# A change to a kernel

A Trainium2 kernel in Tile for eight cores. Each change is traced through the code before it is run; then its result is given, and at the end why.

## The inputs

From the reference program:

~~~python
kernel_name = 'mk_prb_d1_jaxref_r4_b4ee80'
~~~

The reference program's inputs, by name, type and shape, before any split over the cores:

~~~text
L0_attn_x: bfloat16 [2, 2048, 256]
L0_attn_Wq: bfloat16 [256, 256]
L0_attn_Wk: bfloat16 [256, 256]
L0_attn_Wv: bfloat16 [256, 256]
L0_attn_Wo: bfloat16 [256, 256]
L0_attn_bo: bfloat16 [256]
L0_ffn_router_w: bfloat16 [8, 256]
L0_ffn_expert_w1: bfloat16 [8, 1024, 256]
L0_ffn_expert_w2: bfloat16 [8, 256, 1024]
~~~

## The kernel

This version passes the check below.

~~~python
import numpy as np
import ml_dtypes
import concourse.bass as bass
from concourse import mybir
from concourse.libnrt import PhysicalAddress, get_dma_mask_from_physical, logical_to_physical_core_id
BF = mybir.dt.bfloat16
F32 = mybir.dt.float32
U32 = mybir.dt.uint32
AF = mybir.ActivationFunctionType
OP = mybir.AluOpType
AX = mybir.AxisListType
ET = mybir.EngineType
NEG = -1e30
G8 = [list(range(8))]
def input_shard_spec():
    return {}
def pick(mask, used, n):
    out = 0
    for b in range(16):
        if (mask >> b) & 1 and not (used >> b) & 1:
            out |= 1 << b
            n -= 1
            if n == 0:
                return out
    raise AssertionError("not enough DMA engines")
def peers(arm):
    base = arm.logical - arm.logical % 8
    ph = [logical_to_physical_core_id(base + r, arm.node_id_4, trn_type="TRN2") for r in range(8)]
    masks = [get_dma_mask_from_physical(arm.pa.phys, p) for p in ph]
    return arm.logical % 8, [PhysicalAddress.from_phys(p) for p in ph], masks
def plan(masks, ranks, n):
    used, res = 0, {}
    for r in sorted(ranks, key=lambda r: bin(masks[r]).count("1")):
        res[r] = pick(masks[r], used, n)
        used |= res[r]
    return res
def const_bf():
    p = np.arange(128)
    c = {}
    c["ident"] = np.eye(128)
    c["tri"] = (p[:, None] < p[None, :]) * 1.0
    c["ones"] = np.ones((128, 128))
    c["ngti"] = (p[:, None] >= p[None, :]) * -1.0
    c["Pd"] = np.eye(128) - 1 / 256
    c["Po"] = np.full((128, 128), -1 / 256)
    cmN = np.where(p[None, :] > p[:, None], NEG, 0.0)
    c["cmN"] = cmN
    c["bdm"] = (p[:, None] // 16 == p[None, :] // 16) * 1.0
    lm = np.zeros((128, 4, 9))
    for t in range(4):
        for u in range(9):
            lm[:, t, u] = (2 * t + p // 64 < u)
    c["Lm"] = lm.reshape(128, 36)
    c["iotaA"] = np.tile(np.arange(1, 193), (128, 1))
    c["iotaB"] = np.tile(np.concatenate([np.arange(1, 129), np.arange(192, 128, -1)]), (128, 1))
    c["iotaM"] = np.tile(np.concatenate([np.arange(129, 193), np.arange(1, 129)]), (128, 1))
    off, o = {}, 0
    for k, v in c.items():
        off[k] = (o, o + v.shape[1])
        o += v.shape[1]
    return np.concatenate(list(c.values()), 1).astype(ml_dtypes.bfloat16), off
def const_pid():
    p = np.arange(128)
    t = np.zeros((8, 128, 24), np.float32)
    for r in range(8):
        t[r, :, 0] = 192 - p % 64 if r % 2 else 129 + p % 64
        t[r, :, 1] = NEG if r % 4 == 0 else 0.0
        t[r, :, 2 + 4 + (r ^ 1) % 4] = 1.0
        t[r, :, 10:14] = np.arange(4)[None] < r % 4
        t[r, :, 14] = p + 1
        t[r, :, 15:23] = np.arange(8)[None]
    return t
def kernel(tc, ins, outs):
    nc = tc.nc
    V, S, PE, GP, SY = nc.vector, nc.scalar, nc.tensor, nc.gpsimd, nc.sync
    out = outs[0].ap().flatten_outer_dims()
    x = ins["L0_attn_x"].ap().flatten_outer_dims().rearrange("(n p) d -> p n d", p=128)
    cb, off = const_bf()
    cb_d = nc.inline_tensor(cb)
    cp_d = nc.inline_tensor(const_pid())
    import contextlib
    with contextlib.ExitStack() as es:
        sb = es.enter_context(tc.tile_pool(name="sb", bufs=1))
        ps = es.enter_context(tc.tile_pool(name="ps", bufs=2, space=bass.MemoryType.PSUM))
        dr = es.enter_context(tc.tile_pool(name="dr", bufs=1, space=bass.MemoryType.DRAM))
        rm = sb.tile([128, 8, 20], F32, name="rm")
        ma = sb.tile([128, 4, 34], F32, name="ma")
        ymO = sb.tile([128, 4, 256], BF, name="ymO")
        ymS = sb.tile([128, 4, 256], BF, name="ymS")
        ydO = sb.tile([128, 2, 256], BF, name="ydO")
        ydS = sb.tile([128, 2, 256], BF, name="ydS")
        full = sb.tile([128, 8, 4, 256], BF, name="full")
        NS = 18
        cc = es.enter_context(tc.collective(replica_groups=G8, shared_outs=[rm[:], ma[:], ymO[:], ymS[:], ydO[:], ydS[:], full[:]], sems=NS))
        def H():
            return ps.tile([128, 2, 512], F32, name="h", tag="h", bufs=2)
        def Gb(dt=F32, tag="g"):
            return ps.tile([128, 512 if dt == F32 else 1024], dt, name="g" if dt == F32 else "gb", tag=tag, bufs=2)
        sched = es.enter_context(tc.manual_schedule())
        pid = SY.partition_id()
        C = sb.tile([128, cb.shape[1]], BF, name="C")
        ce = off["ngti"][1]
        S.dma_start(out=C[:, 0:ce], in_=cb_d[:, 0:ce])
        xo = sb.tile([128, 5, 256], BF, name="xo")
        SY.dma_start(out=xo[:, 1:5], in_=x[:, bass.ds(pid * 4, 4), :])
        rn = sb.tile([8, 256], BF, name="rn")
        SY.dma_start(out=rn[:], in_=ins["L0_ffn_router_w"][:, :])
        SY.dma_start(out=xo[:, 0:1], in_=x[:, bass.ds((pid * 4 + 31) % 32, 1), :])
        cp = sb.tile([128, 24], F32, name="cp")
        SY.dma_start(out=cp[:], in_=cp_d[bass.ds(pid, 1)].rearrange("o p f -> p (o f)"))
        def c(k):
            a, b = off[k]
            return C[:, a:b]
        ident = c("ident")
        bdm = c("bdm")
        wr = sb.tile([128, 2, 3, 256], BF, name="wr")
        for i, k in enumerate(("Wq", "Wk", "Wv")):
            S.dma_start(out=wr[:, :, i, :], in_=ins["L0_attn_" + k].ap().rearrange("(k p) c -> p k c", p=128))
        S.preload_act_table_set("natural_log_exp_and_others")
        w1n = sb.tile([128, 8, 256], BF, name="w1n")
        SY.dma_start(out=w1n[:], in_=ins["L0_ffn_expert_w1"][bass.ds(pid, 1)].rearrange("o (c p) d -> p (o c) d", p=128))
        SY.dma_start(out=C[:, ce:], in_=cb_d[:, ce:])
        dofs = (pid // 4) * 16
        xf = sb.tile([128, 32, 256], BF, name="xf")
        def load_xf(i):
            o = (16 - dofs if i < 2 else dofs) + (i % 2) * 8
            SY.dma_start(out=xf[:, i * 8:(i + 1) * 8], in_=x[:, bass.ds(o, 8), :])
        load_xf(0)
        w2n = sb.tile([128, 2, 1024], BF, name="w2n")
        SY.dma_start(out=w2n[:], in_=ins["L0_ffn_expert_w2"][bass.ds(pid, 1)].rearrange("o (c p) f -> p (o c) f", p=128))
        load_xf(1)
        load_xf(2)
        load_xf(3)
        Wo = ins["L0_attn_Wo"].ap()
        woA = sb.tile([128, 256], BF, name="woA")
        woL = sb.tile([128, 256], BF, name="woL")
        SY.dma_start(out=woA[:], in_=Wo[64:192, :])
        SY.dma_start(out=woL[0:64], in_=Wo[0:64, :])
        SY.dma_start(out=woL[64:128], in_=Wo[192:256, :])
        bo = sb.tile([1, 256], BF, name="bo")
        SY.dma_start(out=bo[:], in_=ins["L0_attn_bo"].ap().unsqueeze(0))
        zt = sb.tile([128, 512], BF, name="zt")
        V.memset(zt[:], 0.0)
        hw = H()
        def warm(n, w=512):
            for i in range(n):
                PE.matmul(hw[:, i % 2, 0:w], lhsT=zt[:, 0:128], rhs=zt[:, 0:w], start=True, stop=True, skip_group_check=True)
        warm(11)
        qkp = sb.tile([128, 5, 2, 4, 32], BF, name="qkp")
        GP.memset(qkp[:], 0.0)
        GP.memset(qkp[:, :, 1, :, 16:17], 1.0)
        va = sb.tile([128, 5, 4, 17], BF, name="va")
        GP.memset(va[:, :, :, 16:17], 1.0)
        m2 = sb.tile([128, 34], F32, name="m2")
        GP.memset(m2[:], 0.0)
        kcs = sb.tile([128, 2, 9], F32, name="kcs")
        GP.memset(kcs[:], 0.0)
        tmB = sb.tile([64, 9, 128], BF, name="tmB")
        GP.memset(tmB[:], 0.0)
        st6 = sb.tile([128, 5, 6], F32, name="st6")
        mv = sb.tile([128, 5, 2], F32, name="mv")
        xT = sb.tile([128, 2, 5, 128], BF, name="xT")
        rT = sb.tile([128, 2, 8], BF, name="rT")
        lnv = sb.tile([128, 5], F32, name="lnv")
        rstd = sb.tile([128, 5], F32, name="rstd")
        std = sb.tile([128, 5], F32, name="std")
        ngm = sb.tile([128, 5], F32, name="ngm")
        Wc = sb.tile([128, 2, 768], BF, name="Wc")
        px = Gb(BF)
        for k in range(2):
            for t in range(4):
                PE.transpose(px[:, k * 512 + t * 128:k * 512 + (t + 1) * 128], xo[:, 1 + t, k * 128:(k + 1) * 128], ident)
        prt = Gb(BF)
        for k in range(2):
            PE.transpose(prt[:, k * 8:(k + 1) * 8], rn[:, k * 128:(k + 1) * 128], ident[0:8, 0:8])
        S.copy(xT[:, 0, 1:5].rearrange("p t q -> p (t q)"), px[:, 0:512])
        S.copy(xT[:, 1, 1:5].rearrange("p t q -> p (t q)"), px[:, 512:1024])
        for t in (1, 2, 3, 4):
            V.bn_stats(st6[:, t], xo[:, t])
        V.tensor_copy(rT[:].rearrange("p k e -> p (k e)"), prt[:, 0:16])
        for t in (1, 2, 3, 4):
            V.bn_aggr(mv[:, t], st6[:, t])
        V.tensor_scalar(lnv[:, 1:5], mv[:, 1:5, 1], 1e-5, None, op0=OP.add)
        S.activation(lnv[:, 1:5], lnv[:, 1:5], AF.Ln)
        S.activation(rstd[:, 1:5], lnv[:, 1:5], AF.Exp, scale=-0.5)
        S.activation(std[:, 1:5], lnv[:, 1:5], AF.Exp, scale=0.5)
        V.tensor_scalar(ngm[:, 1:5], mv[:, 1:5, 0], -1.0, None, op0=OP.mult)
        psc = Gb(tag="d")
        for k in range(2):
            PE.matmul(psc[:, 64:72], lhsT=c("ones"), rhs=rT[:, k], start=k == 0, stop=k == 1, skip_group_check=True)
        for t in range(4):
            for k in range(2):
                PE.matmul(psc[:, t * 8:(t + 1) * 8], lhsT=xT[:, k, 1 + t], rhs=rT[:, k], start=k == 0, stop=k == 1, skip_group_check=True)
        def wcen(m):
            hp = H()
            for k in range(2):
                P = c("Pd") if k == m else c("Po")
                PE.matmul(hp[:, 0, 0:384].rearrange("p (a b) -> p a b", a=2), lhsT=P, rhs=wr[:, k, 0:2, 64:256], start=k == 0, stop=k == 1)
            for k in range(2):
                P = c("Pd") if k == m else c("Po")
                PE.matmul(hp[:, 1, 0:192], lhsT=P, rhs=wr[:, k, 2, 64:256], start=k == 0, stop=k == 1, skip_group_check=True)
            for k in range(2):
                P = c("Pd") if k == m else c("Po")
                PE.matmul(hp[:, 1, 192:384].rearrange("p (a b) -> p a b", a=3), lhsT=P, rhs=wr[:, k, :, 0:64], start=k == 0, stop=k == 1, skip_group_check=True)
            S.copy(Wc[:, m].rearrange("p (b c) -> p b c", b=2), hp[:, :, 0:384])
        wcen(0)
        wcen(1)
        px2 = Gb(BF)
        for k in range(2):
            PE.transpose(px2[:, k * 128:(k + 1) * 128], xo[:, 0, k * 128:(k + 1) * 128], ident)
        rs8 = sb.tile([128, 8], F32, name="rs8")
        V.tensor_copy(rs8[:], psc[:, 64:72])
        sc = sb.tile([128, 4, 8], F32, name="sc")
        mx = sb.tile([128, 4, 8], F32, name="mx")
        mi = sb.tile([128, 4, 8], U32, name="mi")
        for t in range(4):
            V.scalar_tensor_tensor(sc[:, t], rs8[:], ngm[:, 1 + t:2 + t], psc[:, t * 8:(t + 1) * 8], op0=OP.mult, op1=OP.add)
        for t in range(4):
            V.max(mx[:, t], sc[:, t])
        for t in range(4):
            V.max_index(mi[:, t], mx[:, t], sc[:, t])
        dz = sb.tile([128, 4], F32, name="dz")
        w12 = sb.tile([128, 2, 4], F32, name="w12")
        mif = sb.tile([128, 4, 2], F32, name="mif")
        oh = sb.tile([128, 2, 4, 8], F32, name="oh")
        sel = sb.tile([128, 4, 8], BF, name="sel")
        msg = sb.tile([128, 8, 20], F32, name="msg")
        we = sb.tile([128, 4, 8], F32, name="we")
        we2 = sb.tile([128, 4, 8], F32, name="we2")
        V.tensor_tensor(dz[:], mx[:, :, 1], mx[:, :, 0], op=OP.subtract)
        V.tensor_copy(mif[:], mi[:, :, 0:2])
        V.tensor_tensor(dz[:], dz[:], rstd[:, 1:5], op=OP.mult)
        S.activation(dz[:], dz[:], AF.Exp)
        i8 = cp[:, 15:23].unsqueeze(1).to_broadcast([128, 4, 8])
        for j in range(2):
            V.tensor_tensor(oh[:, j], i8, mif[:, :, j:j + 1].to_broadcast([128, 4, 8]), op=OP.is_equal)
        V.tensor_tensor(sel[:], oh[:, 0], oh[:, 1], op=OP.add)
        pp = Gb(tag="d")
        sl = lambda a, b: sel[:, a:b].rearrange("p t e -> p (t e)")
        onesm = c("ones")
        PE.matmul(pp[:, 0:40].rearrange("p (b e) -> p b e", b=5), lhsT=onesm, rhs=sel[:, 0:1].to_broadcast([128, 5, 8]), start=True, stop=False, skip_group_check=True)
        PE.matmul(pp[:, 0:8], lhsT=c("ngti"), rhs=sel[:, 0], start=False, stop=False, skip_group_check=True)
        PE.matmul(pp[:, 8:32], lhsT=c("tri"), rhs=sl(1, 4), start=False, stop=False, skip_group_check=True)
        for j in range(1, 4):
            PE.matmul(pp[:, 8 * (j + 1):40].rearrange("p (b e) -> p b e", e=8), lhsT=onesm, rhs=sel[:, j:j + 1].to_broadcast([128, 4 - j, 8]), start=False, stop=j == 3, skip_group_check=True)
        V.bn_stats(st6[:, 0], xo[:, 0])
        V.tensor_copy(msg[:, :, 4:8], rstd[:, 1:5].unsqueeze(1).to_broadcast([128, 8, 4]))
        V.tensor_scalar(w12[:, 0], dz[:], 1.0, None, op0=OP.add)
        V.reciprocal(w12[:, 0], w12[:, 0])
        V.tensor_tensor(w12[:, 1], dz[:], w12[:, 0], op=OP.mult)
        V.tensor_tensor(we[:], oh[:, 0], w12[:, 0].unsqueeze(2).to_broadcast([128, 4, 8]), op=OP.mult)
        V.tensor_tensor(we2[:], oh[:, 1], w12[:, 1].unsqueeze(2).to_broadcast([128, 4, 8]), op=OP.mult)
        V.tensor_tensor(we[:], we[:], we2[:], op=OP.add)
        V.tensor_tensor(msg[:, :, 8:12].rearrange("p e t -> p t e"), we[:], std[:, 1:5].unsqueeze(2).to_broadcast([128, 4, 8]), op=OP.mult)
        V.scalar_tensor_tensor(msg[:, :, 0:4].rearrange("p e t -> p t e"), pp[:, 0:32].rearrange("p (t e) -> p t e", t=4), 1.0, sel[:], op0=OP.add, op1=OP.mult)
        V.tensor_copy(msg[:, :, 12:20], pp[:, 32:40].unsqueeze(1).to_broadcast([128, 8, 8]))
        V.bn_aggr(mv[:, 0], st6[:, 0])
        V.tensor_scalar(lnv[:, 0:1], mv[:, 0, 1:2], 1e-5, None, op0=OP.add)
        S.activation(lnv[:, 0:1], lnv[:, 0:1], AF.Ln)
        S.activation(rstd[:, 0:1], lnv[:, 0:1], AF.Exp, scale=-0.5)
        V.tensor_copy(xT[:, :, 0], px2[:, 0:256].rearrange("p (k q) -> p k q", k=2))
        pad = sb.tile([128, 128], BF, name="pad")
        GP.tensor_copy(pad[:], cp[:, 1:2].to_broadcast([128, 128]))
        for arm in tc.SwitchCoreId([ET.Pool], n=128):
            me, pa, masks = peers(arm)
            mk = plan(masks, range(8), 2)
            cc.remote_dma_fused([
                bass.RemoteDMATransfer(dma_engine_mask=mk[r], srcs=[msg[:, r]], dsts=[
                    bass.Dst(rm[:, me % 4 + (4 if r // 4 == me // 4 else 0)], rid=pa[r].rid, pnc=pa[r].pnc, write_sem=cc.sems[0].sem)])
                for r in range(8)])
        cc.wait_inc(cc.sems[0], 16, acquire=[rm[:]])
        w1m = sb.tile([128, 8], F32, name="w1m")
        jk = sb.tile([128, 2, 256], BF, name="jk")
        def w1mean(lo, hi):
            for f in range(lo, hi):
                S.activation(jk[:, f % 2], w1n[:, f], AF.Copy, accum_out=w1m[:, f:f + 1])
        qT = sb.tile([128, 4, 128], BF, name="qT")
        qT2 = sb.tile([128, 4, 128], BF, name="qT2")
        kT = sb.tile([128, 5, 128], BF, name="kT")
        hl = H()
        for t in range(4):
            for k in range(2):
                PE.matmul(hl[:, t // 2, (t % 2) * 192:(t % 2 + 1) * 192], lhsT=xT[:, k, 1 + t], rhs=Wc[:, k, 576:768], start=k == 0, stop=k == 1, skip_group_check=True)
        phl = Gb()
        for k in range(2):
            PE.matmul(phl[:, 0:128], lhsT=xT[:, k, 0], rhs=Wc[:, k, 640:768], start=k == 0, stop=k == 1)
        for t in range(4):
            o = hl[:, t // 2, (t % 2) * 192:(t % 2 + 1) * 192]
            S.activation(qkp[:, 1 + t, :, :, 0:16], o[:, 0:128].rearrange("p (a h e) -> p a h e", a=2, h=4), AF.Copy, scale=rstd[:, 1 + t:2 + t])
        V.tensor_scalar(qkp[:, 0, 1, :, 0:16], phl[:, 0:64].rearrange("p (h e) -> p h e", h=4), rstd[:, 0:1], None, op0=OP.mult)
        V.tensor_scalar(va[:, 0, :, 0:16], phl[:, 64:128].rearrange("p (h e) -> p h e", h=4), rstd[:, 0:1], None, op0=OP.mult)
        for t in range(4):
            o = hl[:, t // 2, (t % 2) * 192:(t % 2 + 1) * 192]
            V.tensor_scalar(va[:, 1 + t, :, 0:16], o[:, 128:192].rearrange("p (h e) -> p h e", h=4), rstd[:, 1 + t:2 + t], None, op0=OP.mult)
        qs = sb.tile([128, 4, 192], F32, name="qs")
        qmx = sb.tile([128, 4, 12], F32, name="qmx")
        qe = sb.tile([128, 4, 192], BF, name="qe")
        kE = sb.tile([128, 4, 192], BF, name="kE")
        kR = sb.tile([128, 4, 192], BF, name="kR")
        vg = sb.tile([128, 4, 192], BF, name="vg")
        kp = sb.tile([128, 4, 192], BF, name="kp")
        def gproj(col):
            hq = [Gb(tag="d"), Gb(tag="d")]
            for t in range(4):
                for k in range(2):
                    PE.matmul(hq[t // 2][:, (t % 2) * 192:(t % 2 + 1) * 192], lhsT=xT[:, k, 1 + t], rhs=Wc[:, k, col:col + 192], start=k == 0, stop=k == 1, skip_group_check=True)
            return hq, [hq[t // 2][:, (t % 2) * 192:(t % 2 + 1) * 192] for t in range(4)]
        hk, hkt = gproj(192)
        pk = Gb(BF)
        pq = Gb(BF)
        PE.transpose(pk[:, 0:128], qkp[:, 0, 1].rearrange("p h e -> p (h e)"), ident)
        for t in range(1, 5):
            PE.transpose(pk[:, t * 128:(t + 1) * 128], qkp[:, t, 1].rearrange("p h e -> p (h e)"), ident)
            PE.transpose(pq[:, (t - 1) * 128:t * 128], qkp[:, t, 0].rearrange("p h e -> p (h e)"), ident)
        S.copy(kT[:].rearrange("p t q -> p (t q)"), pk[:, 0:640])
        V.tensor_copy(qT[:].rearrange("p t q -> p (t q)"), pq[:, 0:512])
        for t in range(4):
            S.activation(kE[:, t], hkt[t], AF.Exp, scale=rstd[:, 1 + t:2 + t])
            S.activation(kR[:, t], hkt[t], AF.Relu, scale=rstd[:, 1 + t:2 + t])
        w1mean(0, 8)
        def nat(w, hh):
            hd = H()
            for u in range(2):
                for j in range(2):
                    h = hh * 2 + j
                    t = w * 2 + u
                    PE.matmul(hd[:, j, u * 256:(u + 1) * 256], lhsT=qT[h * 32:h * 32 + 16, t], rhs=kT[h * 32:h * 32 + 16, t:t + 2].rearrange("p t q -> p (t q)"), start=u == 0, stop=False, skip_group_check=True)
            for j in range(2):
                PE.matmul(hd[:, j].rearrange("p (u b k) -> p u b k", u=2, b=2)[:, :, 1], lhsT=ident, rhs=c("cmN").unsqueeze(1).to_broadcast([128, 2, 128]), start=False, stop=w == 1, skip_group_check=True)
                if w == 0:
                    PE.matmul(hd[:, j, 0:128], lhsT=ident, rhs=pad[:], start=False, stop=True, skip_group_check=True)
            V.tensor_reduce(qkp[:, 1 + w * 2:3 + w * 2, 0, hh * 2:hh * 2 + 2, 16].rearrange("p u j -> p j u"), hd[:].rearrange("p j (u c) -> p j u c", u=2), axis=AX.X, op=OP.max, negate=True)
        w1T = sb.tile([128, 2, 1024], BF, name="w1T")
        w2T = sb.tile([128, 8, 256], BF, name="w2T")
        w1c = sb.tile([128, 8, 256], BF, name="w1c")
        def w1t(k):
            pw = Gb(BF)
            for f in range(8):
                PE.transpose(pw[:, f * 128:(f + 1) * 128], w1c[:, f, k * 128:(k + 1) * 128], ident)
            S.copy(w1T[:, k], pw[:])
        def w2t(f2):
            pw = Gb(BF)
            for f in range(4):
                for k in range(2):
                    PE.transpose(pw[:, f * 256 + k * 128:f * 256 + (k + 1) * 128], w2n[:, k, (f2 * 4 + f) * 128:(f2 * 4 + f + 1) * 128], ident)
            S.copy(w2T[:, f2 * 4:f2 * 4 + 4].rearrange("p f d -> p (f d)"), pw[:])
        GP.tensor_scalar(w1m[:], w1m[:], -1.0 / 256, None, op0=OP.mult)
        GP.tensor_tensor(w1c[:], w1n[:], w1m[:].unsqueeze(2).to_broadcast([128, 8, 256]), op=OP.add)
        wsd = sb.tile([128, 8, 4], BF, name="wsd")
        xgs, wss = {}, {}
        COLS = ((0, 128, 256), (64, 192, 0))
        SS = {}
        PW = {}
        def sbuild(pair):
            a = pair % 2
            for i in (1 - a, a):
                s = pair * 2 + i
                Sx = sb.tile([128, 4, 192], BF, name="Sx", tag="Sx", bufs=8)
                SS[pair, i] = Sx
                for t in (2, 3, 0, 1):
                    V.tensor_scalar(Sx[:, t], c("iotaB") if i else c("iotaM") if a else c("iotaA"), rm[:, s, t:t + 1], rm[:, s, 4 + t:5 + t], op0=OP.is_equal, op1=OP.mult)
        def disp(pair):
            a = pair % 2
            cols = COLS[a]
            mo, md, whole = ((0, 64)[a], 0), ((128, 0)[a], 128), 1 - a
            xg = sb.tile([128, 2, 320], BF, name="xg", tag="xg", bufs=4)
            pg = [Gb(tag="d"), Gb(tag="d")]
            for i in (whole, 1 - whole):
                for t in (2, 3, 0, 1):
                    for k in range(2):
                        s = pair * 2 + i
                        lt = xf[:, s * 4 + t, k * 128:(k + 1) * 128]
                        st = i == whole and t == 2
                        sp = i != whole and t == 1
                        Sx = SS[pair, i]
                        if i == whole and t >= 2:
                            oc = min(cols[i], cols[2])
                            PE.matmul(pg[k][:, oc:oc + 192], lhsT=lt, rhs=Sx[:, t, :], start=st, stop=False, skip_group_check=True)
                            continue
                        PE.matmul(pg[k][:, cols[i]:cols[i] + 128], lhsT=lt, rhs=Sx[:, t, mo[i]:mo[i] + 128], start=False, stop=sp, skip_group_check=True)
                        if t >= 2:
                            PE.matmul(pg[k][:, cols[2]:cols[2] + 64], lhsT=lt, rhs=Sx[:, t, md[i]:md[i] + 64], start=False, stop=False, skip_group_check=True)
            V.tensor_copy(xg[:, 0], pg[0][:, 0:320])
            V.tensor_copy(xg[:, 1], pg[1][:, 0:320])
            xgs[pair] = xg
        def slotw(half):
            pws = Gb()
            for a in range(2):
                pair = half * 2 + a
                mo, md = ((0, 64)[a], 0), ((128, 0)[a], 128)
                for i in range(2):
                    for t in range(4):
                        PE.matmul(pws[:, a * 2 + i:a * 2 + i + 1], lhsT=SS[pair, i][:, t, mo[i]:mo[i] + 128], rhs=wsd[:, pair * 2 + i, t:t + 1], start=t == 0, stop=t == 3, skip_group_check=True)
                for i in range(2):
                    for t in (2, 3):
                        PE.matmul(pws[a * 64:(a + 1) * 64, 4:5], lhsT=SS[pair, i][:, t, md[i]:md[i] + 64], rhs=wsd[:, pair * 2 + i, t:t + 1], start=i == 0 and t == 2, stop=i == 1 and t == 3, skip_group_check=True)
            ws = sb.tile([128, 5], F32, name="ws", tag="ws", bufs=2)
            V.tensor_copy(ws[:], pws[:, 0:5])
            wss[half] = ws
        PTs = {}
        def sct(w, hh):
            hd = H()
            for u in range(2):
                for b in range(2):
                    for j in range(2):
                        h = hh * 2 + j
                        t = w * 2 + u
                        o = (u * 2 + b) * 128
                        PE.matmul(hd[:, j, o:o + 128], lhsT=kT[h * 32:h * 32 + 17, t + b], rhs=qT2[h * 32:h * 32 + 17, t], start=u == 0 and b == 0, stop=w == 1, skip_group_check=True)
            if w == 0:
                for j in range(2):
                    PE.matmul(hd[:, j, 0:128], lhsT=ident, rhs=pad[:], start=False, stop=True, skip_group_check=True)
            PT = sb.tile([128, 2, 512], BF, name="PT", tag="PT", bufs=4)
            S.activation(PT[:], hd[:], AF.Exp, scale=0.25)
            for j in range(2):
                own = PT[:, j].rearrange("p (u b q) -> p u b q", u=2, b=2)[:, :, 1]
                GP.affine_select(out=own, in_=own, pattern=[[0, 2], [1, 128]], compare_op=OP.is_ge, fill=0.0, base=0, channel_multiplier=-1)
            PTs[w, hh] = PT
        SEM_O, SEM_S, SEM_F = 2, 3, 4
        hTs, ysbs = {}, {}
        def ffn1(pair):
            half, a = pair // 2, pair % 2
            if a == 0:
                hTs[half] = sb.tile([128, 8, 640], BF, name="hT", tag="hT", bufs=2)
                ysbs[half] = sb.tile([128, 5, 256], BF, name="ysb", tag="ysb", bufs=2)
            hT, xg = hTs[half], xgs[pair]
            for f2 in range(4):
                hp = H()
                for j in range(2):
                    f = f2 * 2 + j
                    for k in range(2):
                        PE.matmul(hp[:, j, 0:320], lhsT=w1T[:, k, f * 128:(f + 1) * 128], rhs=xg[:, k], start=k == 0, stop=k == 1)
                S.activation(hT[:, f2 * 2:f2 * 2 + 2, a * 320:(a + 1) * 320], hp[:, :, 0:320], AF.Gelu)
        MT = {0: 0, 1: 128, 4: 256, 2: 384, 3: 512}
        def ffn2(half, m):
            hT, ysb, mt = hTs[half], ysbs[half], MT[m]
            py = Gb(tag="d")
            for f in range(8):
                PE.matmul(py[:, 0:256], lhsT=hT[:, f, mt:mt + 128], rhs=w2T[:, f], start=f == 0, stop=f == 7)
            V.tensor_scalar(ysb[:, m], py[:, 0:256], wss[half][:, m:m + 1], None, op0=OP.mult)
        def send(half, which):
            ysb = ysbs[half]
            for arm in tc.SwitchCoreId([ET.Pool], n=128):
                me, pa, masks = peers(arm)
                die = me // 4 if half else 1 - me // 4
                ym, yd = (ymS, ydS) if half else (ymO, ydO)
                sem = cc.sems[SEM_S if half else SEM_O].sem
                if which < 2:
                    grp = [die * 4 + which * 2 + i for i in range(2)]
                    mk = plan(masks, grp, 4)
                    cc.remote_dma_fused([
                        bass.RemoteDMATransfer(dma_engine_mask=mk[r], srcs=[ysb[:, r % 4]], dsts=[
                            bass.Dst(ym[:, me % 4], rid=pa[r].rid, pnc=pa[r].pnc, write_sem=sem)]) for r in grp])
                else:
                    grp = [die * 4 + i for i in range(4)]
                    mk = plan(masks, grp, 2)
                    cc.remote_dma_fused([
                        bass.RemoteDMATransfer(dma_engine_mask=mk[r], srcs=[ysb[(r % 4 // 2) * 64:(r % 4 // 2 + 1) * 64, 4]], dsts=[
                            bass.Dst(yd[(me % 2) * 64:(me % 2 + 1) * 64, me % 4 // 2], rid=pa[r].rid, pnc=pa[r].pnc, write_sem=sem)]) for r in grp])
        al = sb.tile([128, 4, 64], BF, name="al")
        LB = sb.tile([128, 512], BF, name="LB")
        AT = sb.tile([128, 512], BF, name="AT")
        avr = sb.tile([128, 2, 2, 4], F32, name="avr")
        def av(w):
            pav = Gb()
            pv4 = pav[:, 0:136].rearrange("p (u h e) -> p u h e", u=2, h=4)
            for hh in range(2):
                for u in range(2):
                    for j in range(2):
                        for b in range(2):
                            o = (u * 2 + b) * 128
                            PE.matmul(pv4[:, u, hh * 2 + j], lhsT=PTs[w, hh][:, j, o:o + 128], rhs=va[:, w * 2 + u + b, hh * 2 + j], start=b == 0, stop=b == 1, skip_group_check=True)
            V.reciprocal(avr[:, w], pv4[:, :, :, 16])
            V.tensor_tensor(al[:, w * 2:w * 2 + 2].rearrange("p u (h e) -> p u h e", h=4), pv4[:, :, :, 0:16], avr[:, w].unsqueeze(3).to_broadcast([128, 2, 4, 16]), op=OP.mult)
        tmA = sb.tile([128, 8, 128], BF, name="tmA")
        ma_w = sb.tile([128, 4, 34], F32, name="mw")
        pre = sb.tile([128, 34], F32, name="pre")
        preA = sb.tile([128, 128], BF, name="preA")
        Lm = c("Lm").rearrange("p (t u) -> p t u", t=4)
        def gtot():
            hA = H()
            for b, n in ((0, 128), (1, 64)):
                for t in range(4):
                    PE.matmul(hA[:, b, t * 128:(t + 1) * 128], lhsT=kp[0:n, t, 0:128], rhs=vg[0:n, t, 0:128], start=True, stop=True, skip_group_check=True)
            gB = Gb()
            for b, n in ((0, 128), (1, 64)):
                for t in range(4):
                    PE.matmul(gB[0:64, (b * 4 + t) * 64:(b * 4 + t + 1) * 64], lhsT=kp[0:n, t, 128:192], rhs=vg[0:n, t, 128:192], start=True, stop=True, skip_group_check=True)
            gk = Gb()
            for t in range(4):
                PE.matmul(gk[:, 0:9], lhsT=kp[:, t, 0:128], rhs=Lm[:, t], start=t == 0, stop=t == 3, skip_group_check=True)
            for t in range(4):
                PE.matmul(gk[0:64, 16:25], lhsT=kp[:, t, 128:192], rhs=Lm[:, t], start=t == 0, stop=t == 3, skip_group_check=True)
            V.tensor_tensor(tmA[:], hA[:].rearrange("p b (t c) -> p (b t) c", t=4), bdm.unsqueeze(1).to_broadcast([128, 8, 128]), op=OP.mult)
            V.tensor_tensor(tmB[:, 0:8, 64:128], gB[0:64].rearrange("p (t c) -> p t c", t=8), bdm[0:64, 0:64].unsqueeze(1).to_broadcast([64, 8, 64]), op=OP.mult)
            V.tensor_copy(kcs[:, 0], gk[:, 0:9])
            V.tensor_copy(kcs[0:64, 1], gk[0:64, 16:25])
            V.tensor_reduce(m2[:, 0:16], tmA[:, 0:4].rearrange("p t (h e) -> p e t h", e=16), axis=AX.XY, op=OP.add)
            V.tensor_reduce(m2[0:64, 17:33], tmB[:, 0:4, 64:128].rearrange("p t (h e) -> p e t h", e=16), axis=AX.XY, op=OP.add)
            V.tensor_copy(m2[:, 16:17], kcs[:, 0, 8:9])
            V.tensor_copy(m2[:, 33:34], kcs[:, 1, 8:9])
            for arm in tc.SwitchCoreId([ET.Pool], n=128):
                me, pa, masks = peers(arm)
                grp = range(me // 4 * 4, me // 4 * 4 + 4)
                mk = plan(masks, grp, 4)
                cc.remote_dma_fused([
                    bass.RemoteDMATransfer(dma_engine_mask=mk[r], srcs=[m2[:]], dsts=[
                        bass.Dst(ma[:, me % 4], rid=pa[r].rid, pnc=pa[r].pnc, write_sem=cc.sems[1].sem)])
                    for r in grp])
            cc.wait_inc(cc.sems[1], 16, acquire=[ma[:]])
        qsm = sb.tile([128, 48], F32, name="qsm")
        qn = sb.tile([128, 4, 192], BF, name="qn")
        qgA = sb.tile([128, 512], BF, name="qgA")
        qgB = sb.tile([64, 512], BF, name="qgB")
        def gq():
            qe3 = qe[:].rearrange("p t (h e) -> p (t h) e", e=16)
            V.tensor_reduce(qsm[:], qe3, axis=AX.X, op=OP.add)
            V.reciprocal(qsm[:], qsm[:])
            GP.tensor_tensor(qn[:].rearrange("p t (h e) -> p (t h) e", e=16), qe3, qsm[:].unsqueeze(2).to_broadcast([128, 48, 16]), op=OP.mult)
        def gpre():
            V.tensor_tensor(ma_w[:], ma[:], cp[:, 10:14].unsqueeze(2).to_broadcast([128, 4, 34]), op=OP.mult)
            V.tensor_reduce(pre[:], ma_w[:].rearrange("p s f -> p f s"), axis=AX.X, op=OP.add)
            V.tensor_tensor(preA[:].rearrange("p (h e) -> p h e", e=16), pre[:, 0:16].unsqueeze(1).to_broadcast([128, 8, 16]), bdm.rearrange("p (h e) -> p h e", e=16), op=OP.mult)
            V.tensor_tensor(tmB[:, 8, 64:128].rearrange("p (h e) -> p h e", e=16), pre[0:64, 17:33].unsqueeze(1).to_broadcast([64, 4, 16]), bdm[0:64, 0:64].rearrange("p (h e) -> p h e", e=16), op=OP.mult)
            V.tensor_scalar(kcs[:, 0], kcs[:, 0], pre[:, 16:17], 1e-6, op0=OP.add, op1=OP.add)
            V.tensor_scalar(kcs[:, 1], kcs[:, 1], pre[:, 33:34], 1e-6, op0=OP.add, op1=OP.add)
            V.reciprocal(kcs[:], kcs[:])
        def gout():
            pqg = Gb(BF)
            for t in range(4):
                PE.transpose(pqg[:, t * 128:(t + 1) * 128], qn[:, t, 0:128], ident)
                PE.transpose(pqg[0:64, 512 + t * 128:512 + (t + 1) * 128], qn[:, t, 128:192], ident)
            V.tensor_tensor(qgA[:].rearrange("p (u q) -> p u q", u=8), pqg[:, 0:512].rearrange("p (u q) -> p u q", u=8), kcs[:, 0, 0:8].unsqueeze(2).to_broadcast([128, 8, 64]), op=OP.mult)
            V.tensor_tensor(qgB[:].rearrange("p (u q) -> p u q", u=8), pqg[0:64, 512:1024].rearrange("p (u q) -> p u q", u=8), kcs[0:64, 1, 0:8].unsqueeze(2).to_broadcast([64, 8, 64]), op=OP.mult)
        def gout2():
            oA = Gb()
            oB = Gb()
            PE.matmul(oA[:], lhsT=preA[:], rhs=qgA[:], start=True, stop=False, skip_group_check=True)
            for t in range(4):
                if t < 3:
                    PE.matmul(oA[:, (t + 1) * 128:512], lhsT=tmA[:, t], rhs=qgA[:, (t + 1) * 128:512], start=False, stop=False, skip_group_check=True)
                PE.matmul(oA[:, t * 128 + 64:(t + 1) * 128], lhsT=tmA[:, 4 + t], rhs=qgA[:, t * 128 + 64:(t + 1) * 128], start=False, stop=t == 3, skip_group_check=True)
            PE.matmul(oB[:], lhsT=tmB[:, 8], rhs=qgB[:], start=True, stop=False, skip_group_check=True)
            for t in range(4):
                if t < 3:
                    PE.matmul(oB[:, (t + 1) * 128:512], lhsT=tmB[:, t], rhs=qgB[:, (t + 1) * 128:512], start=False, stop=False, skip_group_check=True)
                PE.matmul(oB[:, t * 128 + 64:(t + 1) * 128], lhsT=tmB[:, 4 + t], rhs=qgB[:, t * 128 + 64:(t + 1) * 128], start=False, stop=t == 3, skip_group_check=True)
            V.tensor_copy(AT[:], oA[:])
            V.tensor_copy(LB[64:128], oB[64:128])
        def lout():
            pl = Gb(BF)
            for t in range(4):
                PE.transpose(pl[0:64, t * 128:(t + 1) * 128], al[:, t], ident)
            V.tensor_copy(LB[0:64], pl[0:64, 0:512])
        cnt = sb.tile([128, 8, 8], F32, name="cnt")
        lim = sb.tile([128, 8], F32, name="lim")
        okm = sb.tile([128, 8, 4], F32, name="okm")
        posb = sb.tile([128, 8, 4], BF, name="posb")
        pT = sb.tile([32, 128], BF, name="pT")
        pd = dr.tile([32, 128], BF, name="pd")
        pB = sb.tile([128, 8, 4, 128], BF, name="pB")
        STm = sb.tile([128, 8, 4, 128], BF, name="STm")
        STd = sb.tile([128, 4, 2, 128], BF, name="STd")
        def posn():
            V.tensor_tensor(cnt[:].rearrange("p e s -> p s e"), rm[:, :, 12:20], cp[:, 2:10].unsqueeze(2).to_broadcast([128, 8, 8]), op=OP.mult)
            V.tensor_reduce(lim[:], cnt[:], axis=AX.X, op=OP.add)
            V.tensor_scalar(lim[:], lim[:], -1.0, 320.0, op0=OP.mult, op1=OP.add)
            V.tensor_scalar(lim[:], lim[:], 192.0, 128.0, op0=OP.min, op1=OP.max)
            V.tensor_tensor(okm[:], msg[:, :, 0:4], lim[:].unsqueeze(2).to_broadcast([128, 8, 4]), op=OP.is_le)
            V.tensor_tensor(posb[:], msg[:, :, 0:4], okm[:], op=OP.mult)
            ppb = Gb(BF)
            PE.transpose(ppb[0:32, 0:128], posb[:].rearrange("p e t -> p (e t)"), ident)
            V.tensor_copy(pT[:], ppb[0:32, 0:128])
            SY.dma_start(out=pd[:], in_=pT[:])
            for h_ in range(2):
                SY.dma_start(out=pB[:, h_ * 4:h_ * 4 + 4].rearrange("p e t q -> p (e t q)"), in_=pd[bass.ds(dofs if h_ else 16 - dofs, 16), :].rearrange("a q -> (a q)").partition_broadcast(128))
        def stb():
            for h_ in range(2):
                V.tensor_scalar(STm[:, h_ * 4:h_ * 4 + 4], pB[:, h_ * 4:h_ * 4 + 4], cp[:, 14:15], None, op0=OP.is_equal)
            pBv = pB[:].rearrange("p (j o) t q -> p j o t q", o=2)
            for o in range(2):
                V.tensor_scalar(STd[o * 64:(o + 1) * 64], pBv[o * 64:(o + 1) * 64, :, o, 2:4], cp[o * 64:(o + 1) * 64, 0:1], None, op0=OP.is_equal)
        res = sb.tile([128, 4, 256], BF, name="res")
        accs, oc = [], []
        def comb0():
            accs.extend([Gb(), Gb()])
            for b, acc in enumerate(accs):
                PE.matmul(acc[:], lhsT=ident, rhs=xo[:, 1 + 2 * b:3 + 2 * b].rearrange("p t d -> p (t d)"), start=True, stop=False, skip_group_check=True)
                PE.matmul(acc[:].rearrange("p (t d) -> p t d", t=2), lhsT=c("ones")[0:1, 0:128], rhs=bo[:].unsqueeze(1).to_broadcast([1, 2, 256]), start=False, stop=False, skip_group_check=True)
            oc.extend([accs[t // 2][:, (t % 2) * 256:(t % 2 + 1) * 256] for t in range(4)])
            for t in range(4):
                PE.matmul(oc[t], lhsT=AT[:, t * 128:(t + 1) * 128], rhs=woA[:], start=False, stop=False, skip_group_check=True)
                PE.matmul(oc[t], lhsT=LB[:, t * 128:(t + 1) * 128], rhs=woL[:], start=False, stop=False, skip_group_check=True)
        def comb(half):
            ym, yd = (ymS, ydS) if half else (ymO, ydO)
            for t in range(4):
                if t >= 2:
                    for j in range(2):
                        PE.matmul(oc[t], lhsT=STd[:, half * 2 + j, t - 2], rhs=yd[:, j], start=False, stop=False, skip_group_check=True)
                for e in range(4):
                    PE.matmul(oc[t], lhsT=STm[:, half * 4 + e, t], rhs=ym[:, e], start=False, stop=half == 1 and e == 3, skip_group_check=True)
                if half == 1 and t % 2:
                    b = t // 2
                    (S.copy if b else V.tensor_copy)(res[:, 2 * b:2 * b + 2].rearrange("p t d -> p (t d)"), accs[b][:])
        V.tensor_copy(wsd[:], rm[:, :, 8:12])
        nat(0, 0)
        nat(0, 1)
        sbuild(0)
        nat(1, 0)
        nat(1, 1)
        V.scalar_tensor_tensor(kp[:], kE[:], 1.0, kR[:], op0=OP.min, op1=OP.add)
        hv, hvt = gproj(384)
        for t in range(4):
            S.activation(vg[:, t], hvt[t], AF.Copy, scale=rstd[:, 1 + t:2 + t])
        hq, hqt = gproj(0)
        w1t(0)
        w1t(1)
        pq = Gb(BF)
        for t in range(4):
            PE.transpose(pq[:, t * 128:(t + 1) * 128], qkp[:, 1 + t, 0].rearrange("p h e -> p (h e)"), ident)
        V.tensor_copy(qT2[:].rearrange("p t q -> p (t q)"), pq[:, 0:512])
        sct(0, 0)
        sct(0, 1)
        for b in range(2):
            q3 = hq[b][:, 0:384].rearrange("p (t h e) -> p (t h) e", t=2, e=16)
            V.tensor_reduce(qmx[:, 2 * b:2 * b + 2].rearrange("p t h -> p (t h)"), q3, axis=AX.X, op=OP.max)
            V.tensor_tensor(qs[:, 2 * b:2 * b + 2].rearrange("p t (h e) -> p (t h) e", e=16), q3, qmx[:, 2 * b:2 * b + 2].rearrange("p t h -> p (t h)").unsqueeze(2).to_broadcast([128, 24, 16]), op=OP.subtract)
        disp(0)
        sct(1, 0)
        sct(1, 1)
        for t in range(4):
            S.activation(qe[:, t], qs[:, t], AF.Exp, scale=rstd[:, 1 + t:2 + t])
        sbuild(1)
        gtot()
        ffn1(0)
        av(0)
        av(1)
        disp(1)
        gq()
        sbuild(2)
        w2t(0)
        ffn1(1)
        posn()
        lout()
        w2t(1)
        slotw(0)
        ffn2(0, 0)
        ffn2(0, 1)
        send(0, 0)
        gpre()
        gout()
        disp(2)
        sbuild(3)
        ffn2(0, 4)
        send(0, 2)
        ffn2(0, 2)
        ffn2(0, 3)
        send(0, 1)
        cc.wait_inc(cc.sems[SEM_O], 24, acquire=[ymO[:], ydO[:]])
        gout2()
        ffn1(2)
        stb()
        disp(3)
        slotw(1)
        ffn1(3)
        comb0()
        ffn2(1, 0)
        ffn2(1, 1)
        send(1, 0)
        ffn2(1, 4)
        send(1, 2)
        ffn2(1, 2)
        ffn2(1, 3)
        send(1, 1)
        cc.wait_inc(cc.sems[SEM_S], 24, acquire=[ymS[:], ydS[:]])
        comb(0)
        comb(1)
        for arm in tc.SwitchCoreId([ET.Pool], n=128):
            me, pa, masks = peers(arm)
            m = pick(masks[0], 0, 8)
            for b in range(2):
                if me:
                    cc.remote_dma_fused([bass.RemoteDMATransfer(dma_engine_mask=m, srcs=[res[:, 2 * b:2 * b + 2]], dsts=[
                        bass.Dst(full[:, me, 2 * b:2 * b + 2], rid=pa[0].rid, pnc=pa[0].pnc, write_sem=cc.sems[SEM_F + b * 7 + me - 1].sem)])])
            if me == 0:
                for b in range(2):
                    for r in range(1, 8):
                        cc.wait_inc(cc.sems[SEM_F + b * 7 + r - 1], 8, acquire=[full[:, r, 2 * b:2 * b + 2]])
        for arm in tc.SwitchCoreId([ET.SP, ET.Activation], n=128):
            if arm.logical % 8 == 0:
                for b in range(2):
                    for r in range(8):
                        src = full[:, r, 2 * b:2 * b + 2] if r else res[:, 2 * b:2 * b + 2]
                        o = r * 512 + b * 256
                        (nc.sync if r % 2 else nc.scalar).dma_start(out=out[o:o + 256, :].rearrange("(t p) d -> p t d", p=128), in_=src)
~~~

## The check

Each version is built for the chip and then run in the instruction-level simulator with its race detector on. The run must end, and the outputs must be finite and agree with the reference within bounds. A version can fail by a data race, a semaphore race, a deadlock, NaN or inf, wrong values, a read of memory that it has not written, or a refusal by the build. The simulator fills memory that was never written with NaN and refuses most reads of bytes that still belong to an earlier tile. Tile gives a tile its slot at its first write; tiles of one tag take their slots in the order in which the code first writes them, while other ready work may be reordered; a deadlock over slots is found when the kernel is built.

## Change 1, to the kernel above

~~~diff
--- before.py
+++ after.py
@@ -137,8 +137,9 @@
         SY.dma_start(out=woA[:], in_=Wo[64:192, :])
         SY.dma_start(out=woL[0:64], in_=Wo[0:64, :])
         SY.dma_start(out=woL[64:128], in_=Wo[192:256, :])
-        bo = sb.tile([1, 256], BF, name="bo")
-        SY.dma_start(out=bo[:], in_=ins["L0_attn_bo"].ap().unsqueeze(0))
+        bo = sb.tile([128, 256], BF, name="bo")
+        SY.dma_start(out=bo[:], in_=ins["L0_attn_bo"].ap().partition_broadcast(128))
+        xb = sb.tile([128, 4, 256], F32, name="xb")
         zt = sb.tile([128, 512], BF, name="zt")
         V.memset(zt[:], 0.0)
         hw = H()
@@ -215,6 +216,7 @@
         mi = sb.tile([128, 4, 8], U32, name="mi")
         for t in range(4):
             V.scalar_tensor_tensor(sc[:, t], rs8[:], ngm[:, 1 + t:2 + t], psc[:, t * 8:(t + 1) * 8], op0=OP.mult, op1=OP.add)
+        V.bn_stats(st6[:, 0], xo[:, 0])
         for t in range(4):
             V.max(mx[:, t], sc[:, t])
         for t in range(4):
@@ -230,6 +232,11 @@
         V.tensor_tensor(dz[:], mx[:, :, 1], mx[:, :, 0], op=OP.subtract)
         V.tensor_copy(mif[:], mi[:, :, 0:2])
         V.tensor_tensor(dz[:], dz[:], rstd[:, 1:5], op=OP.mult)
+        V.bn_aggr(mv[:, 0], st6[:, 0])
+        V.tensor_scalar(lnv[:, 0:1], mv[:, 0, 1:2], 1e-5, None, op0=OP.add)
+        S.activation(lnv[:, 0:1], lnv[:, 0:1], AF.Ln)
+        S.activation(rstd[:, 0:1], lnv[:, 0:1], AF.Exp, scale=-0.5)
+        S.copy(xT[:, :, 0], px2[:, 0:256].rearrange("p (k q) -> p k q", k=2))
         S.activation(dz[:], dz[:], AF.Exp)
         i8 = cp[:, 15:23].unsqueeze(1).to_broadcast([128, 4, 8])
         for j in range(2):
@@ -243,7 +250,6 @@
         PE.matmul(pp[:, 8:32], lhsT=c("tri"), rhs=sl(1, 4), start=False, stop=False, skip_group_check=True)
         for j in range(1, 4):
             PE.matmul(pp[:, 8 * (j + 1):40].rearrange("p (b e) -> p b e", e=8), lhsT=onesm, rhs=sel[:, j:j + 1].to_broadcast([128, 4 - j, 8]), start=False, stop=j == 3, skip_group_check=True)
-        V.bn_stats(st6[:, 0], xo[:, 0])
         V.tensor_copy(msg[:, :, 4:8], rstd[:, 1:5].unsqueeze(1).to_broadcast([128, 8, 4]))
         V.tensor_scalar(w12[:, 0], dz[:], 1.0, None, op0=OP.add)
         V.reciprocal(w12[:, 0], w12[:, 0])
@@ -254,11 +260,6 @@
         V.tensor_tensor(msg[:, :, 8:12].rearrange("p e t -> p t e"), we[:], std[:, 1:5].unsqueeze(2).to_broadcast([128, 4, 8]), op=OP.mult)
         V.scalar_tensor_tensor(msg[:, :, 0:4].rearrange("p e t -> p t e"), pp[:, 0:32].rearrange("p (t e) -> p t e", t=4), 1.0, sel[:], op0=OP.add, op1=OP.mult)
         V.tensor_copy(msg[:, :, 12:20], pp[:, 32:40].unsqueeze(1).to_broadcast([128, 8, 8]))
-        V.bn_aggr(mv[:, 0], st6[:, 0])
-        V.tensor_scalar(lnv[:, 0:1], mv[:, 0, 1:2], 1e-5, None, op0=OP.add)
-        S.activation(lnv[:, 0:1], lnv[:, 0:1], AF.Ln)
-        S.activation(rstd[:, 0:1], lnv[:, 0:1], AF.Exp, scale=-0.5)
-        V.tensor_copy(xT[:, :, 0], px2[:, 0:256].rearrange("p (k q) -> p k q", k=2))
         pad = sb.tile([128, 128], BF, name="pad")
         GP.tensor_copy(pad[:], cp[:, 1:2].to_broadcast([128, 128]))
         for arm in tc.SwitchCoreId([ET.Pool], n=128):
@@ -317,7 +318,8 @@
         for t in range(4):
             S.activation(kE[:, t], hkt[t], AF.Exp, scale=rstd[:, 1 + t:2 + t])
             S.activation(kR[:, t], hkt[t], AF.Relu, scale=rstd[:, 1 + t:2 + t])
-        w1mean(0, 8)
+        w1mean(0, 4)
+        V.tensor_reduce(w1m[:, 4:8], w1n[:, 4:8], axis=AX.X, op=OP.add)
         def nat(w, hh):
             hd = H()
             for u in range(2):
@@ -359,6 +361,17 @@
                 SS[pair, i] = Sx
                 for t in (2, 3, 0, 1):
                     V.tensor_scalar(Sx[:, t], c("iotaB") if i else c("iotaM") if a else c("iotaA"), rm[:, s, t:t + 1], rm[:, s, 4 + t:5 + t], op0=OP.is_equal, op1=OP.mult)
+        posf = sb.tile([128, 8, 4], BF, name="posf")
+        rsf = sb.tile([128, 8, 4], BF, name="rsf")
+        def sbuild_pool(pair):
+            a = pair % 2
+            for i in (1 - a, a):
+                s = pair * 2 + i
+                Sx = sb.tile([128, 4, 192], BF, name="Sx", tag="Sx", bufs=8)
+                SS[pair, i] = Sx
+                io = c("iotaB") if i else c("iotaM") if a else c("iotaA")
+                GP.tensor_tensor(Sx[:], io.unsqueeze(1).to_broadcast([128, 4, 192]), rm[:, s, 0:4].unsqueeze(2).to_broadcast([128, 4, 192]), op=OP.is_equal)
+                GP.tensor_tensor(Sx[:], Sx[:], rm[:, s, 4:8].unsqueeze(2).to_broadcast([128, 4, 192]), op=OP.mult)
         def disp(pair):
             a = pair % 2
             cols = COLS[a]
@@ -380,7 +393,7 @@
                         PE.matmul(pg[k][:, cols[i]:cols[i] + 128], lhsT=lt, rhs=Sx[:, t, mo[i]:mo[i] + 128], start=False, stop=sp, skip_group_check=True)
                         if t >= 2:
                             PE.matmul(pg[k][:, cols[2]:cols[2] + 64], lhsT=lt, rhs=Sx[:, t, md[i]:md[i] + 64], start=False, stop=False, skip_group_check=True)
-            V.tensor_copy(xg[:, 0], pg[0][:, 0:320])
+            (S.copy if pair == 0 else V.tensor_copy)(xg[:, 0], pg[0][:, 0:320])
             V.tensor_copy(xg[:, 1], pg[1][:, 0:320])
             xgs[pair] = xg
         def slotw(half):
@@ -584,12 +597,9 @@
         accs, oc = [], []
         def comb0():
             accs.extend([Gb(), Gb()])
-            for b, acc in enumerate(accs):
-                PE.matmul(acc[:], lhsT=ident, rhs=xo[:, 1 + 2 * b:3 + 2 * b].rearrange("p t d -> p (t d)"), start=True, stop=False, skip_group_check=True)
-                PE.matmul(acc[:].rearrange("p (t d) -> p t d", t=2), lhsT=c("ones")[0:1, 0:128], rhs=bo[:].unsqueeze(1).to_broadcast([1, 2, 256]), start=False, stop=False, skip_group_check=True)
             oc.extend([accs[t // 2][:, (t % 2) * 256:(t % 2 + 1) * 256] for t in range(4)])
             for t in range(4):
-                PE.matmul(oc[t], lhsT=AT[:, t * 128:(t + 1) * 128], rhs=woA[:], start=False, stop=False, skip_group_check=True)
+                PE.matmul(oc[t], lhsT=AT[:, t * 128:(t + 1) * 128], rhs=woA[:], start=t % 2 == 0, stop=False, skip_group_check=True)
                 PE.matmul(oc[t], lhsT=LB[:, t * 128:(t + 1) * 128], rhs=woL[:], start=False, stop=False, skip_group_check=True)
         def comb(half):
             ym, yd = (ymS, ydS) if half else (ymO, ydO)
@@ -601,20 +611,17 @@
                     PE.matmul(oc[t], lhsT=STm[:, half * 4 + e, t], rhs=ym[:, e], start=False, stop=half == 1 and e == 3, skip_group_check=True)
                 if half == 1 and t % 2:
                     b = t // 2
-                    (S.copy if b else V.tensor_copy)(res[:, 2 * b:2 * b + 2].rearrange("p t d -> p (t d)"), accs[b][:])
+                    V.tensor_tensor(res[:, 2 * b:2 * b + 2].rearrange("p t d -> p (t d)"), accs[b][:], xb[:, 2 * b:2 * b + 2].rearrange("p t d -> p (t d)"), op=OP.add)
         V.tensor_copy(wsd[:], rm[:, :, 8:12])
         nat(0, 0)
         nat(0, 1)
-        sbuild(0)
         nat(1, 0)
         nat(1, 1)
-        V.scalar_tensor_tensor(kp[:], kE[:], 1.0, kR[:], op0=OP.min, op1=OP.add)
         hv, hvt = gproj(384)
         for t in range(4):
             S.activation(vg[:, t], hvt[t], AF.Copy, scale=rstd[:, 1 + t:2 + t])
         hq, hqt = gproj(0)
-        w1t(0)
-        w1t(1)
+        sbuild(0)
         pq = Gb(BF)
         for t in range(4):
             PE.transpose(pq[:, t * 128:(t + 1) * 128], qkp[:, 1 + t, 0].rearrange("p h e -> p (h e)"), ident)
@@ -625,23 +632,26 @@
             q3 = hq[b][:, 0:384].rearrange("p (t h e) -> p (t h) e", t=2, e=16)
             V.tensor_reduce(qmx[:, 2 * b:2 * b + 2].rearrange("p t h -> p (t h)"), q3, axis=AX.X, op=OP.max)
             V.tensor_tensor(qs[:, 2 * b:2 * b + 2].rearrange("p t (h e) -> p (t h) e", e=16), q3, qmx[:, 2 * b:2 * b + 2].rearrange("p t h -> p (t h)").unsqueeze(2).to_broadcast([128, 24, 16]), op=OP.subtract)
+        w1t(0)
+        sct(1, 0)
+        w1t(1)
+        sct(1, 1)
+        for t in range(4):
+            S.activation(qe[:, t], qs[:, t], AF.Exp, scale=rstd[:, 1 + t:2 + t])
         disp(0)
-        sct(1, 0)
-        sct(1, 1)
-        for t in range(4):
-            S.activation(qe[:, t], qs[:, t], AF.Exp, scale=rstd[:, 1 + t:2 + t])
-        sbuild(1)
+        sbuild_pool(1)
+        V.scalar_tensor_tensor(kp[:], kE[:], 1.0, kR[:], op0=OP.min, op1=OP.add)
+        ffn1(0)
         gtot()
-        ffn1(0)
+        posn()
         av(0)
         av(1)
+        w2t(0)
         disp(1)
+        lout()
+        sbuild(2)
         gq()
-        sbuild(2)
-        w2t(0)
         ffn1(1)
-        posn()
-        lout()
         w2t(1)
         slotw(0)
         ffn2(0, 0)
@@ -649,17 +659,18 @@
         send(0, 0)
         gpre()
         gout()
-        disp(2)
-        sbuild(3)
         ffn2(0, 4)
         send(0, 2)
         ffn2(0, 2)
         ffn2(0, 3)
         send(0, 1)
         cc.wait_inc(cc.sems[SEM_O], 24, acquire=[ymO[:], ydO[:]])
+        disp(2)
+        GP.tensor_tensor(xb[:], xo[:, 1:5], bo[:].unsqueeze(1).to_broadcast([128, 4, 256]), op=OP.add)
+        sbuild(3)
+        stb()
+        ffn1(2)
         gout2()
-        ffn1(2)
-        stb()
         disp(3)
         slotw(1)
         ffn1(3)
~~~

### Trace

1. The hunks in diff order.
   - `bo` becomes [128, 256], loaded by a broadcast DMA; `xb` [128, 4, 256] F32 is new.
   - `V.bn_stats(st6[:, 0]...)` and the halo norm chain (`mv`, `lnv`, `rstd` column 0) move up. The halo `xT` copy goes from V to S and reads `px2` (tag g).
   - `w1mean(0, 8)` becomes `w1mean(0, 4)` plus a V reduce into `w1m[:, 4:8]`.
   - `posf` and `rsf` are declared; `sbuild_pool` (tag Sx) is new.
   - `disp(0)` evacuates `pg[0]` on S.
   - `comb0` loses the residual and bias matmuls; `start` moves to the AT matmul.
   - `comb` adds `xb` while it evacuates.
   - The calls are reordered: sbuild, w1t, disp, kp, ffn1, gtot, posn, w2t, lout, gq, stb, gout2.

2. `bo`. `L0_attn_bo` is one-dimensional, since the old line made [1, 256] with `unsqueeze(0)`. `partition_broadcast(128)` on a 1-D view gives [128, 256], the form that `posn` uses on `pd`. One DMA fills all 128 rows, and a source may repeat. The reader is `GP.tensor_tensor(xb[:], xo[:, 1:5], bo[:].unsqueeze(1).to_broadcast([128, 4, 256]))`: shapes agree and every operand is in SBUF. `xo[:, 1:5]` is loaded at the start. `xb` is written whole before `comb` reads it.

3. Space. `xb` adds 4096 bytes per partition; `bo` stays 512 bytes per partition, because fewer rows reserve the same bytes. `posf` and `rsf` are 64 bytes each. The large tiles are `full` 16384, `xf` 16384, `hT` 20480, `Sx` 12288, `PT` 8192, `pB` 8192 and `STm` 8192; with everything else the sum is about 180 KB before and about 185 KB after, against about 208 KiB (212992 bytes). The margin is wide. `posf` and `rsf` are never read or written, so no unwritten byte is read.

4. Halo chain. Is `rstd[:, 0:1]` written before its readers? V writes `st6[:,0]`, `mv[:,0]` and `lnv[:,0:1]`; S does Ln, Exp, then the copy to `xT[:, :, 0]`. The readers (`phl` matmuls, `qkp[:, 0]`, `va[:, 0]`) come later. `px2` is transposed before `rs8`, so the source exists. Can S and V wait on each other? S waits at Ln for a V add whose predecessors need only S work already issued (such as `rstd[:, 1:5]`). V later waits for the S Exp on `dz`, which follows. No cycle. PSUM is readable by ScalarE, and [128, 2, 128] matches on both sides.

5. `w1m`. S accumulates columns 0 to 3. V reduces `w1n[:, 4:8]`, [128, 4, 256], over X into [128, 4] F32, columns 4 to 7. All eight are sums before `GP.tensor_scalar(w1m[:]...)` scales by -1/256. The V reduce precedes the nat reduces on V and needs only a loaded tensor. Closed.

6. `sbuild_pool(1)`: a=1, i order 0, 1, s=2, 3. For i=0 it takes iotaM, for i=1 iotaB, as `sbuild` would. `io` [128, 192] broadcast to [128, 4, 192] is compared with `rm[:, s, 0:4]` broadcast along 192, then multiplied by `rm[:, s, 4:8]`. The bf16 0/1 intermediate is exact, so the product rounds as the fused form does. The second instruction is in place, element for element, and Tile orders it after the first. Mixed bf16 and F32 on GpSimd also occurs in `w1c`. Is `is_equal` legal there? The Trainium skill describes the Q7 path for TENSOR_TENSOR as an ordinary fp32 elementwise path and forbids only PSUM; nothing here is in PSUM. Whether the compare is specifically accepted stays a small doubt. Sx tiles: 4 pairs × 2 = 8 with `bufs=8`, so no slot is reused.

7. Slots of tag d. `hk` is freed by S (`kE`, `kR`), `hv` by S (`vg`), `hq` by the V `qs` loop. `disp(0)` now follows that loop and `sct(1, *)`. Its two banks are then freed by S.copy and V.tensor_copy, one bank each. `disp(1)` takes them, `ffn2(0, 0..4)` follows, then `disp(2)`, each released by V copies issued earlier on V. No reversal.

8. Tags h and g. Nat takes four H tiles, freed by V reduces before `sbuild(0)`. `sct` tiles are freed by S Exp; between them `w1t(0)` and `w1t(1)` use g and S copies, in the same order on PE and S. `ffn1(0)` H tiles are freed by Gelu, then `gtot` takes one. `gB` and `gk` are freed on V before `posn` takes `ppb`; then come `av` twice, `w2t(0)`, `lout`, `w2t(1)`, `slotw(0)`, `gout`, `gout2`, `slotw(1)`, `accs`. The last two g tiles stay live through `comb`, and no other g tile follows them. PE and reader orders agree throughout.

9. Pool order. `affine_select` and `sbuild_pool(1)` precede `gtot`'s send and wait. `gtot` needs `kp`, written by V after `disp(0)`; its inputs `kE`, `kR` are old, and `vg` is done. The `qn` product comes after that wait, and `xb` after the SEM_O wait. Could the SEM_O wait hang across cores? Each core issues all three half-0 sends first, none of which needs `xb`, `disp(2)` or `stb`. Counts 24 and 16 are unaltered, and the sends per semaphore are too.

10. `posn` moved up. It reads `rm` (acquired by the first wait), `msg` and `cp`; `pd` and `pB` have single writers and later readers. `stb` still precedes `comb`. `lout` writes `LB[0:64]` after both `av`; `gout2` writes `LB[64:128]` before `comb0`. `gout2` needs `qgA`, `qgB` from `gout`, which stays before it, and `gq` precedes `gout`.

11. `comb0` flags. For t=0, `start=True` on columns 0:256 clears the written bits of the whole 2 KiB bank. LB at t=0 accumulates. At t=1 `start=False` meets clear bits in columns 256:512 and overwrites, then LB adds; t=2 and 3 repeat this in the second bank. Does the clear hit a half already summed? No: the odd half never starts. This is the rule the Trainium skill gives on has_written: the first matmul issued in the bank carries the flag and later disjoint columns overwrite.

12. Evacuation. `V.tensor_tensor` has one PSUM input (`accs[b]`) and one SBUF input (`xb`), within the skill's limit of one PSUM tensor for VectorE. At t=1 V reads bank 0 while PE proceeds in bank 1; at t=3 all four e matmuls are finished. The residual x and bias come in once, through `xb`, in fp32, replacing the removed matmuls. `res` is bf16 in both versions.

13. Weighing. No certain fault appears. The riskiest new accesses are the unstarted odd halves in `comb0`, closed by the whole-bank clear at even t, and the GpSimd compare, closed by its all-SBUF operands. The forecast is a pass, with a residual doubt over build acceptance of the Pool compare.

Verdict before the run: it passes the check (chance of passing: 86 in 100).

### Result

The version was refused by the build.

~~~text
AssertionError: tensor_tensor on nc.gpsimd: is_equal with in0 dt.bfloat16, in1 dt.float32 and out dt.bfloat16 has no Pool-engine datapath: with a floating-point out the Pool engine runs only pow, or add, subtract and mult on floating-point inputs (neuron-cc: NCC_IBIR766 "the Pool engine only supports pow/add/subtract/mult for float TensorTensor", or NCC_IXCG966 / NCC_IXCG083 when in0 is a 32- or 64-bit integer); use nc.vector.tensor_tensor
~~~

## Trying a fix

The build refuses a `tensor_tensor` on `nc.gpsimd`: `is_equal` with in0 bf16, in1 float32 and out bf16. As the message puts it for `tensor_tensor`, on a floating-point output the Pool engine runs only pow, or add, subtract and mult on floating-point inputs. The change adds one such line, in `sbuild_pool`: in0 is `io`, a slice of the BF tile `C`; in1 is `rm[:, s, 0:4]`, F32; out is `Sx`, BF. The call `sbuild_pool(1)` reaches it. Step 6 left this compare as a small doubt and did not settle it. A repair can run the compare on an engine with that datapath, and the message names `nc.vector.tensor_tensor`. The following Pool `mult` is an allowed operation and keeps its part of the work there. The other new Pool operation, into `xb`, is an add of floats and is legal; no second compare runs on Pool through `tensor_tensor`.

~~~diff
--- before.py
+++ after.py
@@ -371,5 +371,5 @@
                 SS[pair, i] = Sx
                 io = c("iotaB") if i else c("iotaM") if a else c("iotaA")
-                GP.tensor_tensor(Sx[:], io.unsqueeze(1).to_broadcast([128, 4, 192]), rm[:, s, 0:4].unsqueeze(2).to_broadcast([128, 4, 192]), op=OP.is_equal)
+                V.tensor_tensor(Sx[:], io.unsqueeze(1).to_broadcast([128, 4, 192]), rm[:, s, 0:4].unsqueeze(2).to_broadcast([128, 4, 192]), op=OP.is_equal)
                 GP.tensor_tensor(Sx[:], Sx[:], rm[:, s, 4:8].unsqueeze(2).to_broadcast([128, 4, 192]), op=OP.mult)
         def disp(pair):
~~~

VectorE already compares broadcast operands in `oh` and mixes F32 with bf16 in `preA`. The 0/1 mask is exact in bf16, and Tile makes the Pool `mult` wait for it. VectorE issues both compares before anything of its own that needs their products, so no cycle arises. Eight Sx tiles still fill eight slots and space is unchanged. The remaining risk is a fault that the early refusal hid, in the reordered PSUM slots, the `comb0` flags or the unused tiles `posf` and `rsf`. Chance of passing: 86 in 100.

The patched version passed the check.

The run confirms that the refused compare was the only fault that this check finds, and that its place on VectorE fits the new order; the patched version was not run on a chip. The patch cures the fault for the check. It gives up half of the move to Pool in `sbuild_pool(1)`: each `Sx` tile's compare is VectorE's, its `mult` Pool's. The printed code shows no other place to mend.

## Why change 1 failed

The deciding rule is the builder's, stated in its message: an ALU operation that VectorE runs on given dtypes need not have a Pool datapath, whatever memory the operands are in. Before the change the kernel kept to this rule: `sbuild` did compare and product on VectorE with `V.tensor_scalar(..., op0=OP.is_equal, op1=OP.mult)`, and its Pool `tensor_tensor` calls were an add (`w1c`) and a product (`qn`).

On a chip. The build refuses this version, so no program exists and nothing reaches a chip.

The trace in hindsight. Step 6 reached the right line and asked "Is `is_equal` legal there?", then answered with memory space: "nothing here is in PSUM". It took the ordinary fp32 elementwise path to cover any ALU operation, which does not follow. Its comparison with `w1c` supported mixed dtypes only, because that line uses `OP.add`. Step 13 repeated the error by saying the compare was "closed by its all-SBUF operands", though it kept a residual doubt over the build.

The printed code held a warning: before the change the kernel's `GP.tensor_tensor` calls use add and mult, while its `OP.is_equal` calls (`oh`, `STm`, `STd`, `sbuild`) all sit on `V`.

Step 3's space estimate left a wide margin. No space refusal appeared, and the patched version keeps those tiles.

Step 9 lists the `cc.wait_inc` calls in Pool's order, as if they held `qn` and `xb` back. By default such a call only declares a count and executes nothing; later accesses to the `acquire=` buffers wait for it. This had no part in the refusal.

To carry over. When an elementwise operation moves from VectorE to GpSimd, check the ALU operation together with the input and output dtypes, not only the memory space: by this message a Pool `tensor_tensor` with a floating-point output cannot do `is_equal`.
